# A change to a kernel

A Trainium2 kernel in raw Bass. Each change is traced through the code before it is run; then its result is given, and at the end why.

## The inputs

From the reference program:

~~~python
kernel_name = 'mk_metaformer_d2_conv_nhwc384_r4_b9c3c1'
~~~

The reference program's inputs, by name, type and shape:

~~~text
x: float32 [16, 32, 32, 96]
L0_conv_Wc: float32 [96, 96]
L0_conv_bc: float32 [96]
L0_conv_Wo: float32 [96, 96]
L0_conv_bo: float32 [96]
L0_conv_W1h: float32 [2, 96]
L0_conv_b1h: float32 [2]
L0_conv_W2h: float32 [1024, 8]
L0_conv_b2h: float32 [1024]
L0_conv_W1w: float32 [2, 96]
L0_conv_b1w: float32 [2]
L0_conv_W2w: float32 [1024, 8]
L0_conv_b2w: float32 [1024]
L0_ffn_gate_w: float32 [96, 4]
L0_ffn_gate_b: float32 [4]
L0_ffn_w1: float32 [4, 96, 384]
L0_ffn_b1: float32 [4, 384]
L0_ffn_w2: float32 [4, 384, 96]
L0_ffn_b2: float32 [4, 96]
L1_conv_W_in: float32 [96, 428]
L1_conv_W_conv: float32 [3, 3, 1, 224]
L1_conv_b_conv: float32 [224]
L1_conv_dt_bias: float32 [12]
L1_conv_A_log: float32 [12]
L1_conv_D_param: float32 [12]
L1_conv_gamma: float32 [192]
L1_conv_beta: float32 [192]
L1_conv_W_out: float32 [192, 96]
L1_ffn_gate_w: float32 [96, 4]
L1_ffn_gate_b: float32 [4]
L1_ffn_w1: float32 [4, 96, 384]
L1_ffn_b1: float32 [4, 384]
L1_ffn_w2: float32 [4, 384, 96]
L1_ffn_b2: float32 [4, 96]
~~~

## The kernel

This version passes the check below. Parts that the changes do not touch are left out, as marked.

~~~python
from contextlib import ExitStack
import concourse.bass as bass
from concourse import mybir
ALU = mybir.AluOpType
ACT = mybir.ActivationFunctionType
AX = mybir.AxisListType
F32 = mybir.dt.float32
F32R = mybir.dt.float32r
P = 128
IMG, SIDE, D = 16, 32, 96
PACK = P // SIDE
G = IMG // PACK
Q = 4
NQ = SIDE // Q
NT = G * NQ
BANK = 512
# ... lines 17 to 19 left out
NEXP, HID = 4, 384
NC = NEXP * HID // P
CPE = HID // P
INNER, NH, HD, NS = 192, 12, 16, 16
CONV = INNER + 2 * NS
XB = CONV + NS
TAPS = 9
CENTRE = TAPS // 2
# ... lines 28 to 33 left out
SLOTS = 2
CONVD = CONV + NH
PARTS = [0, 2 * SLOTS * Q * P, 3 * SLOTS * Q * P]
# ... lines 37 to 39 left out
SPLIT = max(SPLITS[-1], PARTS[-1])
# ... lines 41 to 54 left out
class Chain:
    def __init__(self, eng, sem):
        self.eng, self.sem, self.base, self.n = eng, sem, 0, 0
    def done(self, ins):
        ins.then_inc(self.sem, 1)
        self.n += 1
    def wait(self):
        self.eng.wait_ge(self.sem, self.base + self.n)
    def link(self, ins):
        self.done(ins)
        self.wait()
# ... lines 66 to 71 left out
def metaformer(nc, inp, out, stop=9):
    with ExitStack() as ctx:
        def sb(name, shape, dt=F32):
# ... lines 75 to 77 left out
        ps = ctx.enter_context(nc.psum_tensor("ps", [P, 8, BANK], F32))
        xr = sb("residual", [P, G, SIDE, D])
# ... lines 80 to 83 left out
        whole = consts[:, 3 * P:4 * P]
        tri = consts[:, 4 * P:4 * P + SIDE]
        lower = consts[:, 4 * P + SIDE:CONSTS].rearrange("p (a b) -> p a b", b=NEXP)
# ... lines 87 to 94 left out
        b2 = sb("b2", [D, NEXP])
        gw = sb("gw", [D + 1, NEXP])
        xn = sb("xn", [P, SIDE, D])
        rounded = sb("rounded", [P, 2, SPLIT], F32R)
        w1r, w2r, xtr, hidr, gwr = (rounded[:, :, a:b] for a, b in zip(SPLITS[:-1], SPLITS[1:]))
        w2r = w2r.rearrange("p s (c d) -> p s c d", d=D)
        hidr = hidr.rearrange("p s (r n) -> p s r n", r=RING)
        xtr = xtr.rearrange("p s (t n) -> p s t n", t=2)
        x3, rest, wtap, wrest, wright, wz = (rounded[:, :, a:b] for a, b in zip(PARTS[:-1], PARTS[1:]))
        x3 = x3.rearrange("p s (n k t) -> p s n k t", n=2, k=SLOTS)
        rest = rest[:, 0, :].rearrange("p (k t) -> p k t", k=SLOTS)
        wtap = wtap.rearrange("p s (n y c) -> p s n y c", n=2, y=ROWS3)
        wrest = wrest[:, 0, :].rearrange("p (y c) -> p y c", y=ROWS3)
# ... lines 108 to 114 stand in the diff
                n *= s
            ap = arena[:, top[0]:top[0] + n]
            top[0] += n
            assert top[0] <= ARENA, top[0]
            names = "abcd"[:len(shape)]
# ... lines 120 to 126 stand in the diff
        rhs0 = part(NV)
        w2z = part(2, SIDE * SIDE)
        xt0 = part(2 * BANK)
        vc = part(SIDE, NV)
        vh = part(SIDE, D)
        oh = part(SIDE, D)
        yb = part(2, 2 * SIDE)
        ywt = part(2 * SIDE)
        yt = part(2, P)
        row_max = part(SIDE)
        row_sum = part(SIDE)
        row_inv = part(SIDE)
# ... lines 139 to 145 stand in the diff
        gd = part(Q, NEXP)
        gth = part(Q, NEXP)
        gn = part(Q, NEXP)
        ge = part(Q, NEXP)
        gmask = part(Q, NEXP)
        gcmp = part(Q, NEXP, NEXP)
# ... lines 152 to 195 stand in the diff
        ones_set, prep_pe, prep_done = sem("ones_set"), sem("prep_pe"), sem("prep_done")
        stage_end, waited = sem("stage_end"), sem("waited")
        var_ready, rstd_ready = sem("var_ready"), sem("rstd_ready")
        m_ln, m_b01_pe, m_b01_ev = sem("m_ln"), sem("m_b01_pe"), sem("m_b01_ev")
        m_v_pe, m_v_ev, m_yb, m_yt_pe, m_yt_ev = (sem(n) for n in ("m_v_pe", "m_v_ev", "m_yb", "m_yt_pe", "m_yt_ev"))
        m_z_pe, m_sub, m_exp, m_at, m_w_pe, m_w_add = (sem(n) for n in ("m_z_pe", "m_sub", "m_exp", "m_at", "m_w_pe", "m_w_add"))
        ffn_sems = []
        for l in range(2):
            ffn_sems.append({n: sem(f"f{l}_{n}") for n in (
# ... lines 205 to 211 stand in the diff
        def experts_due(t, c, lag):
            first, last = (isinstance(t, int) and t == n for n in (0, NT - 1))
            for before in (0, 1):
                e, n = divmod(c - lag + NC * before, CPE)
                if n == CPE - 1 and 0 <= e < NEXP and not (before and (first or c >= NC)):
                    yield before, e
        def layer_norm(dve, ch, src, dst, n, width, which_eps, count, ready, part=None, own=None):
            if part != 1:
                row_stats(dve, ch, src, n, width, which_eps, own or token_norm)
            if part == 0:
                return
            _, mom, _, has_rstd = own or token_norm
            dve.wait_ge(has_rstd, count)
            mo = mom[:, :, 0:n]
            for r in range(n):
                i = dve.tensor_scalar(dst(r), src(r), mo[:, 0, r:r + 1], mo[:, 5, r:r + 1], ALU.subtract, ALU.mult)
# ... lines 228 to 230 left out
        y_norm = (stats_y, moments_y, s["var_y"], s["rstd_y"])
        def row_stats(dve, ch, src, n, width, which_eps, own):
            sums, mom, has_var, _ = own
            for r in range(n):
                i = dve.bn_stats(sums[:, r, :], src(r))
                ch.done(i)
            ch.wait()
            sv = sums[:, 0:n, :]
            mo = mom[:, :, 0:n]
            ch.done(dve.tensor_tensor(mo[:, 0, :], sv[:, :, 1], sv[:, :, 4], ALU.add))
            ch.done(dve.tensor_tensor(mo[:, 1, :], sv[:, :, 1], sv[:, :, 4], ALU.subtract))
# ... lines 242 to 245 left out
            dve.tensor_scalar(mo[:, 4, :], mo[:, 3, :], 1.0 / width, which_eps, ALU.mult, ALU.add).then_inc(has_var, 1)
        def rstd(pool, n, count, own=None):
# ... lines 248 to 250 left out
        LN_FFN0 = G
# ... lines 252 to 268 left out
        def quad(g, r, lag):
            i = row(g, r, lag)
            return None if i is None or i % Q else i // Q
        T_AHEAD, U_LAG = 3, 11
        BETWEEN = (T_AHEAD + U_LAG) // Q + 1
        def before_t(g, k):
            return g * (3 * NQ) + (k + 2 * (max(0, k - (BETWEEN - 1)) if isinstance(g, int) else k - (BETWEEN - 1)))
        def before_u(g, c):
            return g * (3 * NQ) + (2 * c + (min(c + BETWEEN, NT) if isinstance(g, int) else c + BETWEEN))
        @block.sync
        def _(sp_):
            sp_.dma_start(consts[:, :], inp["consts"]).then_inc(const_in, 16)
            for g in range(G):
                if g:
                    sp_.wait_ge(x_in, 64 * g)
                for b in range(PACK):
                    sp_.dma_start(xr[b * SIDE:(b + 1) * SIDE, g, :, :],
                                  inp["x"][g * PACK + b].rearrange("h w d -> w h d")).then_inc(x_in, 16)
                if g == 0:
                    sp_.dma_start(wc[0:D, 0:D], inp["Wc"]).then_inc(mix_in, 16)
                    sp_.dma_start(wc[0:D, D:D + 1], inp["bc"]).then_inc(mix_in, 16)
                    sp_.dma_start(wo_t[0:D, :], inp["WoT"]).then_inc(mix_in, 16)
                    sp_.dma_start(bo[D:D + 1, :], inp["bo"]).then_inc(mix_in, 16)
                    sp_.dma_start(rhs0[0:D + 1, 2 * D:NV], inp["W1T"]).then_inc(mix_in, 16)
                    sp_.wait_ge(ones_set, 1)
                    for m in range(2):
                        for c in range(SEG):
                            sp_.dma_start(w2z[8 * c:8 * c + 8, m, c * P:(c + 1) * P], inp["W2T"][m, c]).then_inc(mix_in, 16)
                        sp_.dma_start(w2z[64:65, m, :], inp["b2z"][m]).then_inc(mix_in, 16)
            def ffn_weights(l):
                w = inp["ffn"][l]
                sp_.dma_start(w1[0:D, :].rearrange("p (e h) -> p e h", h=HID), w["w1"].rearrange("e d h -> d e h")).then_inc(ffn_in, 16)
                sp_.dma_start(w1[D:D + 1, :], w["b1"]).then_inc(ffn_in, 16)
                sp_.dma_start(w2[:, :, :], w["w2"].rearrange("e (c p) d -> p (e c) d", p=P)).then_inc(ffn_in, 16)
                sp_.dma_start(b2[:, :], w["b2T"]).then_inc(ffn_in, 16)
                sp_.dma_start(gw[0:D, :], w["gate_w"]).then_inc(ffn_in, 16)
# ... lines 305 to 311 stand in the diff
                    sp_.dma_start(wtap0[D + n:D + n + 1, CENTRE, CONV:CONV + NH], inp["dt_bias"]).then_inc(ssm_in, 16)
                sp_.dma_start(winx[0:D, :], inp["Win_x"]).then_inc(ssm_in, 16)
                for n in range(2):
                    sp_.dma_start(wtap0[D + n:D + n + 1, CENTRE, 0:CONV], inp["b_conv"]).then_inc(ssm_in, 16)
                sp_.dma_start(wcv[0:D, :, :], inp["W_conv"].partition_broadcast(D)).then_inc(ssm_in, 16)
                sp_.dma_start(a_log, inp["A_log"].partition_broadcast(P)).then_inc(ssm_in, 16)
                sp_.dma_start(d_par, inp["D_param"].partition_broadcast(P)).then_inc(ssm_in, 16)
                sp_.dma_start(gamma[0:D, :], inp["gamma"]).then_inc(ssm_in, 16)
# ... lines 320 to 332 stand in the diff
            ch = Chain(pool, pool_chain)
            def ffn(f, ln_before):
                def tile(t, par=None):
                    par = t % 2 if par is None else par
                    last = isinstance(t, int) and t == NT - 1
                    for n, c in enumerate(POOL_CHUNKS):
                        pool.wait_ge(f["gelu"], t * NC + (c + 1))
                        r = c % RING
# ... lines 341 to 346 stand in the diff
            ch.link(pool.memset(yt[:, :, :], 1.0))
            pool.memset(w2z[:, :, :], 0.0).then_inc(ones_set, 1)
            with pool.Fori(0, G) as g:
                rstd(pool, SIDE, g + 1)
            if stop >= 2:
# ... lines 352 to 361 stand in the diff
                    need(pool, s["d_pe"], g * SIDE + (Q * c + i + 1 - Q))
# ... lines 363 to 368 stand in the diff
                def decayed(g, i):
                    pool.wait_ge(s["state"], g * SIDE + (i + 1))
                    if i % Q == 0:
                        pool.wait_ge(s["ex"], g * NQ + (i // Q + 1))
                    pool.tensor_tensor(st1[:, :, :], st[:, :, :],
                                       ex3[:, i // Q % 2, 2, i % Q, :].unsqueeze(2).to_broadcast([P, NH, HD]), ALU.mult).then_inc(s["s1"], 1)
                def step(g, r):
# ... lines 376 to 381 stand in the diff
                        steps_from(g, c, 1)
                        pool.wait_ge(s["w"], g * NQ + (c + 1))
                        scaled(c, xw, wdt[:, :, :], "xw")
                        scaled(c, xd, d_par.unsqueeze(1).to_broadcast([P, Q, NH]), "xd")
                    if (c := quad(g, r, 6)) is not None:
                        steps_from(g, c, 2)
                    if (c := quad(g, r, 7)) is not None:
                        steps_from(g, c, 3)
                    if (c := quad(g, r, 9)) is not None:
                        rstd(pool, Q, g * NQ + (c + 1), y_norm)
                    if (k := quad(g, r, -6)) is not None:
                        rstd(pool, Q, g * NQ + (LN_MIX1 + k + 1))
                steps_of_rows(pool, step)
            if stop >= 4:
                ffn(ffn_sems[1], LN_FFN1)
        @block.scalar
        def _(act):
            act.sem_inc(m_b01_ev, 2)
            with act.Fori(0, G) as g:
                def evacuate(k, dst):
                    act.wait_ge(m_b01_pe, g * (2 * NQ) + (k + 1))
                    act.copy(dst, bank(k % 2)[0:dst.shape[0], 0:dst.shape[1]]).then_inc(m_b01_ev, 1)
                evacuate(0, xt0[0:D, 0:BANK])
                for r in range(SIDE // 2):
                    q = r // 2 + 1
                    if r % 2 == 0 and q < NQ:
                        evacuate(q, xt0[0:D, q % 2 * BANK:(q % 2 + 1) * BANK])
# ... lines 409 to 438 left out
            if stop >= 2:
                act.wait_ge(stage_end, 1)
                act.wait_ge(ffn_in, 16 * 6)
                ffn(ffn_sems[0])
            if stop >= 3:
                act.wait_ge(ssm_in, 16 * 13)
                act.activation(a_exp, a_log, ACT.Exp).then_inc(act_chain, 1)
                act.sem_inc(s["b0_ev"], 1)
                act.wait_ge(prep_done, 2)
                def spread(g, k):
                    act.wait_ge(s["b0_pe"], before_t(g, k) + 1)
                    act.copy(x3[0:D, 0, 0, k % SLOTS, :], bank(0)[0:D, :]).then_inc(s["hi"], 1)
                def moved(dst, src, side):
                    dst, src = (a.rearrange("p s (a w) -> p s a w", w=SIDE) for a in (dst, src))
# ... lines 453 to 459 left out
                def shift_rest(g, k):
                    here = x3[:, :, 0, k % SLOTS, :]
                    moved(x3[third[3], :, 1, k % SLOTS, :], here[third[1]], 1)
                    for n, half in enumerate((0, 1, 0)):
                        ins = moved(rest[third[n], k % SLOTS, :].unsqueeze(1), here[third[2], half:half + 1], 1)
                    ins.then_inc(s["x3"], 1)
                def conv_tanh(g, i):
                    act.wait_ge(s["cv"], g * SIDE + (i + 1))
                    need(act, s["cv_ev"], g * SIDE + i)
                    act.activation(th[:, 0:CONV], bank(1 + i % 2)[:, 0:CONV], ACT.Tanh).then_inc(s["cv_th"], 1)
                def decays(g, c):
                    act.wait_ge(s["cs"], g * NQ + (c + 1))
                    act.activation(ex3[:, c % 2, :, :, :].rearrange("p a b c -> p (a b c)"), bank(7)[:, 0:3 * Q * NH], ACT.Exp).then_inc(s["ex"], 1)
                def pair_decay(g, i):
                    act.wait_ge(s["d_pe"], g * SIDE + (i + 1))
                    act.activation(ll[:, i % 2, :, :].rearrange("p a b -> p (a b)"), bank(4)[:, 0:NH * SIDE], ACT.Exp).then_inc(s["l"], 1)
                def z_tanh(g, q, n):
                    act.wait_ge(s["z_pe"], g * (2 * NQ) + (2 * q + n + 1))
                    need(act, s["z_ev"], g * (2 * NQ) + (2 * q + n))
                    act.activation(thz[0:D, :], bank(3)[0:D, :], ACT.Tanh).then_inc(s["z_th"], 1)
# ... lines 480 to 482 left out
                def step(g, r):
                    if (i := row(g, r, 0)) is not None:
                        conv_tanh(g, i)
                    if (k := quad(g, r, 1 - T_AHEAD)) is not None:
                        shift_rest(g, k)
                    if (c := quad(g, r, 5)) is not None:
                        decays(g, c)
                    if (c := quad(g, r, U_LAG)) is not None:
                        affine(g, c, 0)
                    if (q := quad(g, r, 4)) is not None:
                        z_tanh(g, q, 0)
                    if (q := quad(g, r, 5)) is not None:
                        z_tanh(g, q, 1)
                    if (c := quad(g, r, U_LAG)) is not None:
                        affine(g, c, 1)
                    if (k := quad(g, r, -T_AHEAD)) is not None:
                        spread(g, k)
                    if (i := row(g, r, 5)) is not None:
                        pair_decay(g, i)
                    if (k := quad(g, r, -T_AHEAD)) is not None:
                        shift_most(g, k)
                    if (q := quad(g, r, 3)) is not None:
# ... lines 505 to 507 left out
            if stop >= 4:
                act.wait_ge(stage_end, 3)
                act.wait_ge(ffn_in, 16 * 12)
                ffn(ffn_sems[1])
        @block.tensor
        def _(pe):
# ... lines 514 to 522 stand in the diff
                def bank01(k):
                    pe.wait_ge(m_b01_ev, g * (2 * NQ) + (k + 1))
                def to_columns(q):
                    pe.wait_ge(m_ln, g * NQ + (q + 1))
                    bank01(q)
                    for i in range(Q):
                        ins = pe.transpose(bank(q % 2)[0:D, i * P:(i + 1) * P], xn[:, Q * q + i, :], ident)
                    ins.then_inc(m_b01_pe, 1)
                to_columns(0)
                pe.wait_ge(m_w_add, g * NQ + NQ)
                for r in range(SIDE // 2):
# ... lines 534 to 536 left out
                            to_columns(q + 1)
                        pe.wait_ge(m_b01_ev, g * (2 * NQ) + (2 + q + 1))
                    if r >= 2:
                        pe.wait_ge(m_v_ev, g * (SIDE // 2) + (r - 1))
                    for i in range(2):
                        h = 2 * r + i
# ... lines 543 to 549 stand in the diff
                pe.wait_ge(m_yt_ev, g + 1)
                for m in range(2):
                    for n in range(2):
                        ins = pe.matmul(bank(6 - 2 * m + n), yt[0:65, m, :], w2z[0:65, m, n * BANK:(n + 1) * BANK], start=True, stop=True)
                    ins.then_inc(m_z_pe, 1)
                for m in range(2):
                    pe.wait_ge(m_at, g * 2 + (m + 1))
                    for q in range(NQ):
                        if m == 0:
# ... lines 559 to 565 stand in the diff
                                pb = slice(b * SIDE, (b + 1) * SIDE)
                                val = vh[pb, w, :] if m == 0 else vc[pb, w, 0:D]
                                ins = pe.matmul(bank(2 * m + q % 2)[pb, i * D:(i + 1) * D], at[pb, m, :, w], val, start=True, stop=True)
                        ins.then_inc(m_b01_pe if m == 0 else m_w_pe, 1)
            def product(dst, left, right, start=True, stop=True):
                pe.matmul(dst, left[0], right[0], start=start, stop=False)
                pe.matmul(dst, left[1], right[0], start=False, stop=False)
                return pe.matmul(dst, left[0], right[1], start=False, stop=stop)
            def halves(a):
                return a[:, 0], a[:, 1]
            def ffn(f):
                def x_in_columns(t):
                    pe.wait_ge(f["ln"], t + 1)
                    need(pe, f["xt"], t)
                    for i in range(Q):
                        ins = pe.transpose(bank(4)[0:D, i * P:(i + 1) * P], xn4[:, i, :], ident)
                    ins.then_inc(f["xt_pe"], 1)
                def y_in_rows(t, e):
                    pe.wait_ge(f["y_ev"], t * NEXP + (e + 1))
                    need(pe, f["comb"], t * NEXP + (e - 1))
                    for i in range(Q):
                        ins = pe.transpose(bank(6 + e % 2)[:, i * D:(i + 1) * D], yte[0:D, e % 2, i * P:(i + 1) * P], ident[0:D, 0:D])
                    ins.then_inc(f["yt_pe"], 1)
# ... lines 589 to 598 left out
                def tile(t, par=None):
# ... lines 600 to 604 left out
                    for c in range(2 * NC if last else NC):
                        if c < NC:
                            up(t, par, c)
                        if c == 0:
                            for i in range(Q):
                                ins = product(bank(5)[:, i * NEXP:(i + 1) * NEXP], halves(xtr[0:D + 1, :, par, i * P:(i + 1) * P]), halves(gwr[0:D + 1, :, :]))
                            ins.then_inc(f["gate_pe"], 1)
# ... lines 612 to 620 left out
            if stop >= 2:
                pe.wait_ge(stage_end, 1)
                ffn(ffn_sems[0])
            if stop >= 3:
                pe.wait_ge(prep_done, 2)
                def to_columns(g, k):
                    pe.wait_ge(s["ln"], g * NQ + (k + 1))
                    pe.wait_ge(s["b0_ev"], before_t(g, k) + 1)
                    for i in range(Q):
                        ins = pe.transpose(bank(0)[0:D, i * P:(i + 1) * P], xn[:, k % 2 * Q + i, :], ident)
                    ins.then_inc(s["b0_pe"], 1)
                def conv(g, i):
# ... lines 633 to 639 left out
                    dst = bank(1 + i % 2)
                    for y in rows:
                        slot = (h + y) // Q % SLOTS
                        tokens = slice((h + y) % Q * P, ((h + y) % Q + 1) * P)
                        c = CONV if y else CONVD
                        for n in range(2):
                            for x_part, w_part in ((0, 0), (0, 1), (1, 0)):
                                pe.matmul(dst[:, 0:c], x3[:, x_part, n, slot, tokens], wtap[:, w_part, n, y + 1, 0:c],
                                          start=(y == 0 and n == x_part == w_part == 0), stop=False)
                        k = D if y else D + 2
                        ins = pe.matmul(dst[:, 0:c], rest[0:k, slot, tokens], wrest[0:k, y + 1, 0:c], start=False, stop=(y == rows[-1]))
                    ins.then_inc(s["cv"], 1)
                def z_columns(g, q, n):
                    need(pe, s["z_ev"], g * (2 * NQ) + (2 * q + n))
                    if n == 0:
                        need(pe, s["o_add"], g * NQ + (q - 2))
                    product(bank(3)[0:D, :], halves(wz[0:D, :, n, :]), halves(x3[0:D, :, 0, q % SLOTS, :])).then_inc(s["z_pe"], 1)
                def sums(g, c):
                    pe.wait_ge(s["a"], g * NQ + (c + 1))
                    a = av[:, c % 2, :, :].rearrange("p a b -> p (a b)")
                    for n, w in enumerate((upto, later, whole)):
                        ins = pe.matmul(bank(7)[:, n * Q * NH:(n + 1) * Q * NH], w, a, start=True, stop=True)
                    ins.then_inc(s["cs"], 1)
                def pairs(g, i):
# ... lines 664 to 674 stand in the diff
                    c, j = i // Q, i % Q
                    if j == 0:
                        pe.wait_ge(s["xdt"], g * NQ + (c + 1))
# ... lines 678 to 687 stand in the diff
                            ins = pe.matmul(bank(5)[pb, n * HD:(n + 1) * HD], mm[pb, i % 2, n, :], xdt[pb, c % 2, j, n, :], start=True, stop=True)
# ... lines 689 to 699 stand in the diff
                    for i in range(Q):
                        ins = pe.transpose(bank(0)[0:D, i * P:(i + 1) * P], u4[:, i, n * D:(n + 1) * D], ident)
                    ins.then_inc(s["b0_pe"], 1)
                def project(g, c):
                    pe.wait_ge(s["gate"], g * NQ + (c + 1))
                    last = 2 * (c + 3)
                    pe.wait_ge(s["z_ev"], g * (2 * NQ) + (min(last, 2 * NT) if isinstance(g, int) else last))
                    for i in range(Q):
                        for n in range(2):
                            ins = pe.matmul(bank(3)[:, i * D:(i + 1) * D], g4[0:D, n, i * P:(i + 1) * P], wout[0:D, n, :], start=(n == 0), stop=(n == 1))
                    ins.then_inc(s["o_pe"], 1)
                def step(g, r):
                    if (i := row(g, r, 0)) is not None:
                        conv(g, i)
                    if (c := quad(g, r, U_LAG)) is not None:
                        u_columns(g, c, 0)
                    if (q := quad(g, r, 4)) is not None:
                        z_columns(g, q, 0)
                    if (q := quad(g, r, 5)) is not None:
                        z_columns(g, q, 1)
                    if (k := quad(g, r, -T_AHEAD)) is not None:
# ... lines 721 to 723 left out
                    if (c := quad(g, r, 5)) is not None:
                        sums(g, c)
                    if (c := quad(g, r, U_LAG)) is not None:
                        u_columns(g, c, 1)
                    if (c := quad(g, r, 14)) is not None:
# ... lines 729 to 732 left out
            if stop >= 4:
                pe.wait_ge(stage_end, 3)
                ffn(ffn_sems[1])
            pe.wait_ge(waited, held[0])
        def split(dve, ch, src, dst):
            ch.link(dve.tensor_copy(dst[:, 0], src))
            return dve.tensor_tensor(dst[:, 1], src, dst[:, 0].bitcast(F32), ALU.subtract)
        def mixer1(dve, ch):
# ... lines 741 to 751 stand in the diff
            for n in range(2):
                ch.done(split(dve, ch, by_row[:, :, 1 - n, 0:CONV], wtap[0:D, :, n, :, 0:CONV]))
            ch.done(split(dve, ch, by_row[:, 1, 1, CONV:CONVD], wtap[0:D, :, 0, 1, CONV:CONVD]))
            ch.link(split(dve, ch, by_row[:, :, 2, 0:CONV], wright[0:D]))
            third = [slice(n * SIDE, (n + 1) * SIDE) for n in range(4)]
            for n in range(2):
                ch.done(dve.tensor_copy(wtap[third[3], :, n, :, 0:CONV], wright[third[n]].bitcast(F32)))
            for n, half in enumerate((0, 0, 1)):
                ch.done(dve.tensor_copy(wrest[third[n], :, 0:CONV], wright[third[2], half].bitcast(F32)))
            bias, parts, picked = wtap0[D:D + 2, CENTRE, :], wrest[D:D + 2, 1, :], wtap0[D:D + 2, 0, :]
            ch.link(dve.tensor_copy(parts, bias))
            ch.link(dve.tensor_tensor(picked, bias, parts.bitcast(F32), ALU.subtract))
            ch.link(dve.tensor_scalar(picked, picked, ident[D:D + 2, D + 1:D + 2], None, ALU.mult))
            ch.link(dve.scalar_tensor_tensor(parts, parts.bitcast(F32), ident[D:D + 2, D:D + 1], picked, ALU.mult, ALU.add))
            dve.sem_inc(prep_done, 1)
            dve.memset(st[:, :, :], 0.0).then_inc(s["state"], 1)
            def conv_silu(g, i):
                b = bank(1 + i % 2)
                dve.wait_ge(s["cv_th"], g * SIDE + (i + 1))
                ch.done(dve.tensor_copy(dtr[:, i // Q % 2, i % Q, :], b[:, CONV:CONV + NH]))
                dve.scalar_tensor_tensor(xbc[:, i // Q % 2, i % Q, 0:CONV], th[:, 0:CONV], 1.0, b[:, 0:CONV], ALU.add, ALU.mult).then_inc(s["cv_ev"], 1)
            def weigh(g, c):
                dve.wait_ge(s["ex"], g * NQ + (c + 1))
                dve.tensor_tensor(wdt[:, :, :], dt[:, c % 2, :, :], ex3[:, c % 2, 1, :, :], ALU.mult).then_inc(s["w"], 1)
            def attend(g, i):
                dve.wait_ge(s["l"], g * SIDE + (i + 1))
                ch.link(dve.tensor_tensor(gmk, bank(4)[:, NH * SIDE:NH * SIDE + SIDE], tri, ALU.mult))
                dve.tensor_tensor(mm[:, i % 2, :, :], ll[:, i % 2, :, :], gmk.unsqueeze(1).to_broadcast([P, NH, SIDE]), ALU.mult).then_inc(s["m"], 1)
            def gather(g, i):
                c, j = i // Q, i % Q
                y = yy[:, c % 2, j, :].rearrange("p (h e) -> p h e", e=HD)
                heads = bank(5)[:, 0:2 * INNER].rearrange("p (a h e) -> p a h e", a=2, e=HD)
                dve.wait_ge(s["y_pe"], g * SIDE + (i + 1))
                ch.link(dve.tensor_tensor(y, heads[:, 1], ex3[:, c % 2, 0, j, :].unsqueeze(2).to_broadcast([P, NH, HD]), ALU.mult))
                dve.tensor_tensor(y, y, heads[:, 0], ALU.add).then_inc(s["y"], 1)
                dve.wait_ge(s["s1"], g * SIDE + (i + 1))
                dve.wait_ge(s["ds_pe"], g * SIDE + (i + 1))
                if i % SIDE == SIDE - 1:
                    dve.memset(st[:, :, :], 0.0).then_inc(s["state"], 1)
                else:
                    dve.tensor_tensor(st[:, :, :], st1[:, :, :], bank(6)[:, 0:INNER].rearrange("p (h e) -> p h e", e=HD), ALU.add).then_inc(s["state"], 1)
                if j == 0:
                    dve.wait_ge(s["xd"], g * NQ + (c + 1))
                dve.wait_ge(s["y"], g * SIDE + (i + 1))
                ch.done(dve.tensor_tensor(y, y, xd[:, c % 2, j, :, :], ALU.add))
            flat = lambda a: a.rearrange("p a b -> p (a b)")
            def time_steps_begin(g, q):
                x = flat(dtr[:, q % 2, :, :])
                ch.wait()
# ... lines 801 to 807 stand in the diff
                u, r, r2, p = sp[:, 1, :], sp[:, 2, :], sp[:, 3, :], sp[:, 4, :]
                ch.link(dve.tensor_scalar(r, u, 2.0, None, ALU.add))
                ch.link(dve.reciprocal(r, r))
                ch.link(dve.tensor_tensor(r, r, u, ALU.mult))
                ch.link(dve.tensor_tensor(r2, r, r, ALU.mult))
                ch.link(dve.tensor_scalar(p, r2, 1.0 / 15, None, ALU.mult))
                for k in (13, 11, 9, 7, 5, 3):
                    ch.link(dve.scalar_tensor_tensor(p, p, 1.0 / k, r2, ALU.add, ALU.mult))
                ch.link(dve.scalar_tensor_tensor(p, p, 1.0, r, ALU.add, ALU.mult))
                ch.link(dve.scalar_tensor_tensor(flat(dt[:, q % 2, :, :]), p, 2.0, sp[:, 5, :], ALU.mult, ALU.add))
                dve.tensor_tensor(av[:, q % 2, :, :], dt[:, q % 2, :, :], neg_a.unsqueeze(1).to_broadcast([P, Q, NH]), ALU.mult).then_inc(s["a"], 1)
# ... lines 819 to 821 left out
            def z_silu(g, q, n):
                dve.wait_ge(s["z_th"], g * (2 * NQ) + (2 * q + n + 1))
                need(dve, s["gate"], g * NQ + (q - 1))
                dve.scalar_tensor_tensor(szt[0:D, q % 2, n, :], thz[0:D, :], 1.0, bank(3)[0:D, :], ALU.add, ALU.mult).then_inc(s["z_ev"], 1)
            def gate(g, c):
                dve.wait_ge(s["b0_ev"], before_u(g, c) + 3)
                dve.wait_ge(s["z_ev"], g * (2 * NQ) + (2 * c + 2))
                ch.done(dve.tensor_tensor(g4[0:D, 0, :], g4[0:D, 0, :], szt[0:D, c % 2, 0, :], ALU.mult))
                dve.tensor_tensor(g4[0:D, 1, :], g4[0:D, 1, :], szt[0:D, c % 2, 1, :], ALU.mult).then_inc(s["gate"], 1)
# ... lines 831 to 833 left out
            def add_output(g, c):
                dve.wait_ge(s["o_pe"], g * NQ + (c + 1))
                rows = quad_rows(g, c)
                dve.tensor_tensor(rows, rows, bank(3)[:, 0:Q * D].rearrange("p (a b) -> p a b", b=D), ALU.add).then_inc(s["o_add"], 1)
            def norm_y(g, c, part):
                if part == 0:
                    ch.wait()
                layer_norm(dve, ch, lambda n: yy[:, c % 2, n, :], lambda n: u4[:, n, :], Q, INNER, 1e-5, g * NQ + (c + 1), s["u"], part, y_norm)
            def norm_x(g, k, part):
                layer_norm(dve, ch, lambda n: quad_rows(g, k)[:, n, :], lambda n: xn[:, k % 2 * Q + n, :], Q, D, 1e-6, g * NQ + (LN_MIX1 + k + 1), s["ln"], part)
            def step(g, r):
                ch.wait()
                if (c := quad(g, r, 12)) is not None:
                    gate(g, c)
                if (i := row(g, r, 0)) is not None:
                    conv_silu(g, i)
                if (c := quad(g, r, 10)) is not None:
                    norm_y(g, c, 1)
                if (k := quad(g, r, -5)) is not None:
                    norm_x(g, k, 1)
                if (c := quad(g, r, 5)) is not None:
# ... lines 855 to 862 stand in the diff
                    z_silu(g, q, 1)
                if (k := quad(g, r, -T_AHEAD)) is not None:
                    low(g, k)
                if (c := quad(g, r, 14)) is not None:
# ... lines 867 to 872 stand in the diff
                    norm_x(g, k, 0)
                if (q := quad(g, r, 3)) is not None:
                    time_steps_begin(g, q)
            steps_of_rows(dve, step, lambda g: ch.enter(g, SSMC), lambda: ch.leave(G - 1, SSMC))
            dve.wait_ge(s["o_add"], G * NQ)
        @block.vector
        def _(dve):
            ch = Chain(dve, dve_chain)
            ch.done(dve.memset(xt0[D:D + 1, :], 1.0))
            ch.done(dve.memset(rhs0[D:D + 1, 0:D], 0.0))
            dve.wait_ge(mix_in, 16 * 23)
            ch.done(dve.tensor_copy(rhs0[0:D, 0:D], wo_t[0:D, :]))
            dve.wait_ge(prep_pe, 1)
            ch.done(dve.tensor_copy(rhs0[0:D, D:2 * D], bank(5)[0:D, 0:D]))
            ch.wait()
            dve.tensor_tensor(rhs0[D:D + 1, D:2 * D], bank(5)[D:D + 1, 0:D], bo[D:D + 1, :], ALU.add).then_inc(prep_done, 1)
            dve.sem_inc(m_w_add, NQ)
            def normalise(g):
                dve.wait_ge(x_in, g * 64 + 64)
                layer_norm(dve, ch, lambda r: xr[:, g, r, :], lambda r: xn[:, r, :], SIDE, D, 1e-6, g + 1, m_ln)
            def group(g):
                dve.wait_ge(m_v_ev, g * (SIDE // 2) + SIDE // 2)
                ch.done(dve.tensor_copy(yb[:, 0, :].rearrange("p (e h) -> p e h", e=2), vc[:, :, 2 * D:2 * D + 2].rearrange("p h e -> p e h")))
                ch.link(dve.tensor_copy(yb[:, 1, :].rearrange("p (e h) -> p e h", e=2), vc[:, :, 2 * D + 2:NV].rearrange("p h e -> p e h")))
                dve.transpose(ywt, yb[:, 1, :]).then_inc(m_yb, 1)
                ch.done(dve.transpose(vh[:, :, :].rearrange("p w d -> p d w"), vc[:, :, 0:D].rearrange("p h d -> p d h")))
                ch.done(dve.tensor_tensor(xr[:, g, :, :], xr[:, g, :, :], vc[:, :, D:2 * D], ALU.add))
                for m in range(2):
# ... lines 901 to 903 left out
                    dve.tensor_tensor(sc[:, :, :], z, row_max.unsqueeze(2).to_broadcast([P, SIDE, SIDE]), ALU.subtract).then_inc(m_sub, 1)
# ... lines 905 to 909 left out
                ch.wait()
# ... lines 911 to 926 left out
            def ffn(f, ln_before):
# ... lines 928 to 931 left out
                def combine(t, par, e):
                    dve.wait_ge(f["yt_pe"], t * NEXP + (e + 1))
                    need(dve, f["comb"], t * NEXP + e)
                    for i in range(Q):
                        row = token_rows(t)[:, i, :]
                        ins = dve.scalar_tensor_tensor(row, bank(6 + e % 2)[:, i * D:(i + 1) * D], gm[:, par, i, e:e + 1], row, ALU.mult, ALU.add)
                    ins.then_inc(f["comb"], 1)
# ... lines 939 to 945 left out
                def gate_rank(t):
                    dve.wait_ge(f["gate_d"], t + 1)
                    other = gd[:, :, :].unsqueeze(2).to_broadcast([P, Q, NEXP, NEXP])
                    own = gd[:, :, :].unsqueeze(3).to_broadcast([P, Q, NEXP, NEXP])
# ... lines 950 to 970 left out
                def tile(t, par=None):
# ... lines 972 to 975 left out
                    for c in range(2 * NC if last else NC):
# ... lines 977 to 993 left out
                        for before, e in experts_due(t, c, LAG + 3):
                            if e == 0:
                                ch.wait()
# ... lines 997 to 1003 left out
                dve.wait_ge(stage_end, 1 if ln_before == LN_FFN0 else 3)
                dve.wait_ge(ffn_in, 96 if ln_before == LN_FFN0 else 192)
# ... lines 1006 to 1014 left out
                dve.wait_ge(f["comb"], NT * NEXP)
            dve.sem_inc(stage_end, 1)
            if stop >= 2:
                ffn(ffn_sems[0], LN_FFN0)
                dve.sem_inc(stage_end, 1)
            if stop >= 3:
                mixer1(dve, ch)
                dve.sem_inc(stage_end, 1)
            if stop >= 4:
                ffn(ffn_sems[1], LN_FFN1)
                dve.sem_inc(stage_end, 1)
# ... lines 1026 to 1034 left out
    one = k // SIDE == l // SIDE
# ... lines 1036 to 1067 left out
~~~

## The check

Each version is built for the chip and then run in the instruction-level simulator with its race detector on. The run must end, and the outputs must be finite and agree with the reference within bounds. A version can fail by a data race, a semaphore race, a deadlock, NaN or inf, wrong values, a read of memory that it has not written, or a refusal by the build. The simulator fills memory that was never written with NaN and refuses most reads of bytes that still belong to an earlier tile. The race detector takes semaphore waits and drains, with what follows from them, as order. Queue order serves between TensorE's matmuls and transposes, except in the row-tile case below; on another engine it does not order a compute instruction's write after an earlier compute instruction's read, whatever the distance. It also counts as data races, when nothing orders them, two engines on one PSUM bank and 32-partition quadrant, reads included; two matmuls from different row tiles of one tiling mode into one bank and quadrant; and two Pool instructions in which different Q7 cores both read or both write the same 16 partitions, the cores being counted from each operand's start partition. A wait on an engine's compute instruction covers its earlier compute instructions. Most reads of SBUF or PSUM bytes last written under another tensor's name are refused, padding included.

## Change 1, to the kernel above

~~~diff
--- before.py
+++ after.py
@@ -108,7 +108,7 @@
         wright = wright.rearrange("p s (y c) -> p s y c", y=ROWS3)
         wz = wz.rearrange("p s (n d) -> p s n d", n=2)
         arena = sb("arena", [P, ARENA])
-        top = [0]; tops = []
+        top = [0]
         def part(*shape):
             n = 1
             for s in shape:
@@ -120,7 +120,7 @@
             if len(shape) == 1:
                 return ap
             return ap.rearrange(f"p ({' '.join(names)}) -> p {' '.join(names)}", **dict(zip(names[1:], shape[1:])))
-        tops.append(top[0]); top[0] = 0
+        top[0] = 0
         wc = part(D + 1)
         wo_t = part(D)
         bo = part(D)
@@ -139,7 +139,7 @@
         sc = part(SIDE, SIDE)
         at = part(2, SIDE, SIDE)
         ohw = vh
-        tops.append(top[0]); top[0] = 0
+        top[0] = 0
         xn4 = part(Q, D)
         hid = part(RING, BANK)
         yte = part(2, BANK)
@@ -152,44 +152,50 @@
         geq = part(Q, NEXP, NEXP)
         gcol = part(4, Q)
         gm = part(2, Q, NEXP)
-        tops.append(top[0]); top[0] = 0
-        xbc = part(2, Q, XB)
-        after = top[0]
+        prep = top[0]
         wz0 = part(2, D)
         winx = part(CONV)
         wcv = part(TAPS, CONV)
         wtap0 = part(TAPS, CONVD)
         a_log = part(NH)
         a_exp = part(NH)
-        top[0] = after
-        szt = part(2, 2, BANK)
-        rr = part(Q, NH, SIDE)
-        yy = part(2, Q, INNER)
-        dtr = part(2, Q, NH)
-        th = part(BANK)
-        thz = part(BANK)
+        keep = top[0]
         neg_a = part(NH)
         d_par = part(NH)
         gamma = part(2)
         beta = part(2)
         wout = part(2, D)
+        rest_of_arena = top[0]
+        top[0] = 0
+        xbc = part(2, Q, XB)
+        szt = part(2, 2, BANK)
+        yy = part(2, Q, INNER)
+        dtr = part(2, Q, NH)
+        th = part(CONV)
+        thz = part(BANK)
+        ll = part(2, NH, SIDE)
+        mm = part(2, NH, SIDE)
+        gmk = part(SIDE)
+        st = part(NH, HD)
+        st1 = part(NH, HD)
+        u4 = part(Q, INNER)
+        assert 2 * Q * XB <= prep and top[0] <= keep
+        top[0] = rest_of_arena
         sp = part(6, Q * NH)
         dt = part(2, Q, NH)
         av = part(2, Q, NH)
         ex3 = part(2, 3, Q, NH)
         wdt = part(Q, NH)
-        ll = part(2, NH, SIDE)
-        gmk = part(SIDE)
-        mm = part(2, NH, SIDE)
-        bt = part(2, Q, SIDE)
+        bt = part(Q, SIDE)
+        b_apart = part(2, Q, P)
         ct = part(2, Q, SIDE)
         xdt = part(2, Q, NH, HD)
         xw = part(2, Q, NH, HD)
         xd = part(2, Q, NH, HD)
-        st = part(NH, HD)
-        st1 = part(NH, HD)
-        u4 = part(Q, INNER)
         g4 = part(2, BANK)
+        rr = part(Q, NH, SIDE)
+        spare = xn[:, 2 * Q:, :].rearrange("p a b -> p (a b)")
+        b_rows, c_apart = (spare[:, n * 2 * Q * P:(n + 1) * 2 * Q * P].rearrange("p (k q t) -> p k q t", k=2, q=Q) for n in range(2))
         const_in, mix_in, ffn_in, x_in = sem("const_in"), sem("mix_in"), sem("ffn_in"), sem("x_in")
         ssm_in, x_out = sem("ssm_in"), sem("x_out")
         dve_chain, pool_chain, act_chain = sem("dve_chain"), sem("pool_chain"), sem("act_chain")
@@ -205,7 +211,7 @@
                 "ln", "xt_pe", "xt", "gate_pe", "gate_d", "tanh", "up", "gelu", "low", "low_pool", "down", "y_ev", "yt_pe", "comb")})
         s = {n: sem("s_" + n) for n in (
             "ln", "b0_pe", "b0_ev", "hi", "x3", "cv", "cv_th", "cv_ev", "z_pe", "z_th", "z_ev", "raw", "exp_dt", "a", "cs", "ex",
-            "w", "bt", "r", "xdt", "xw", "xd", "d_pe", "l", "m", "y_pe", "y", "ds_pe", "s1", "state", "u", "gate", "o_pe", "o_add", "var_y", "rstd_y")}
+            "w", "folded", "bt", "apart", "r", "xdt", "xw", "xd", "d_pe", "l", "m", "y_pe", "y", "ds_pe", "s1", "state", "u", "gate", "o_pe", "o_add", "var_y", "rstd_y")}
         block = ctx.enter_context(nc.Block())
         def bank(b, n=1):
             return ps[:, b:b + n, :].rearrange("p a b -> p (a b)")
@@ -305,7 +311,7 @@
                 sp_.dma_start(gw[D:D + 1, :], w["gate_b"]).then_inc(ffn_in, 16)
             ffn_weights(0)
             if stop >= 3:
-                sp_.wait_ge(stage_end, 2)
+                sp_.wait_ge(stage_end, 1)
                 sp_.dma_start(wz0[0:D, :, :], inp["Win_z"]).then_inc(ssm_in, 16)
                 sp_.dma_start(wtap0[0:D, CENTRE, CONV:CONV + NH], inp["Win_dt"]).then_inc(ssm_in, 16)
                 for n in range(2):
@@ -320,13 +326,19 @@
                 sp_.dma_start(beta[0:D, :], inp["beta"]).then_inc(ssm_in, 16)
                 sp_.dma_start(wout[0:D, :, :], inp["W_out"]).then_inc(ssm_in, 16)
             if stop >= 4:
+                sp_.wait_ge(stage_end, 2)
                 ffn_weights(1)
-            sp_.wait_ge(stage_end, stop if stop < 4 else 4)
+            if stop < 4:
+                sp_.wait_ge(stage_end, stop)
             sp_.wait_ge(ffn_in, 96)
             for g in range(G):
+                if stop >= 4:
+                    sp_.wait_ge(ffn_sems[1]["comb"], (g + 1) * NQ * NEXP)
                 for b in range(PACK):
                     sp_.dma_start(out[g * PACK + b].rearrange("h w d -> w h d"),
                                   xr[b * SIDE:(b + 1) * SIDE, g, :, :]).then_inc(x_out, 16)
+            if stop >= 4:
+                sp_.wait_ge(stage_end, 4)
             sp_.wait_ge(x_out, 16 * IMG)
         @block.gpsimd
         def _(pool):
@@ -341,6 +353,18 @@
                         pool.tensor_tensor(hidr[:, 1, r, :], hid[:, r, :], hidr[:, 0, r, :].bitcast(F32), ALU.subtract).then_inc(f["low_pool"], 1)
                         if n == 0 and not last:
                             rstd(pool, Q, t + (ln_before + 2))
+                        if ln_before == LN_FFN0 and isinstance(t, int) and t == NT - 2:
+                            fold(n)
+                def fold(n):
+                    if n == 0:
+                        pool.wait_ge(ssm_in, 16 * 13)
+                        ch.link(pool.tensor_scalar(winx[0:D, :], winx[0:D, :], 0.5, None, ALU.mult))
+                        ch.done(pool.tensor_scalar(wz0[0:D, :, :], wz0[0:D, :, :], 0.5, None, ALU.mult))
+                    for t in range(2 * n, min(2 * n + 2, TAPS)):
+                        ch.done(pool.tensor_tensor(wtap0[0:D, t, 0:CONV], winx[0:D, :], wcv[0:D, t, :], ALU.mult))
+                    if 2 * n < TAPS <= 2 * n + 2:
+                        ch.wait()
+                        pool.sem_inc(s["folded"], 1)
                 rstd(pool, Q, ln_before + 1)
                 tiles(pool, tile)
             ch.done(pool.memset(half_neg[:, :], -0.5))
@@ -352,10 +376,13 @@
                 ffn(ffn_sems[0], LN_FFN0)
             if stop >= 3:
                 pool.wait_ge(stage_end, 2)
-                ch.done(pool.memset(rounded[:, :, 0:PARTS[4]].bitcast(F32), 0.0))
+                pool.memset(rounded[:, :, PARTS[2]:PARTS[4]].bitcast(F32), 0.0).then_inc(ones_set, 1)
+                ch.done(pool.memset(rounded[:, :, 0:PARTS[2]].bitcast(F32), 0.0))
+                ch.done(pool.memset(b_rows, 0.0))
                 ch.link(pool.memset(xbc[:, :, :, CONV:XB], 0.0))
                 pool.memset(rest[D:D + 2, :, :].bitcast(F32), 1.0).then_inc(ones_set, 1)
                 pool.wait_ge(prep_done, 2)
+                pool.wait_ge(ones_set, 3)
                 def steps_from(g, c, i):
                     if i == 0:
                         pool.wait_ge(s["a"], g * NQ + (c + 1))
@@ -363,6 +390,16 @@
                     pool.tensor_tensor(
                         rr[:, i, :, :], av[:, c % 2, i, :].unsqueeze(2).to_broadcast([P, NH, SIDE]),
                         tri.unsqueeze(1).to_broadcast([P, NH, SIDE]), ALU.mult).then_inc(s["r"], 1)
+                def images_apart(g, c):
+                    pool.wait_ge(s["bt"], g * NQ + (c + 1))
+                    own = whole.rearrange("p (b n) -> p b n", b=PACK).unsqueeze(1)
+                    def spread(dst, src, n):
+                        dst = dst.rearrange("p q (b n) -> p q b n", b=PACK)[:, :, :, 0:n]
+                        shape = [P, Q, PACK, n]
+                        return pool.tensor_tensor(dst, src.unsqueeze(2).to_broadcast(shape), own[:, :, :, 0:n].to_broadcast(shape), ALU.mult)
+                    spread(b_apart[:, c % 2], bt[:, :, :], SIDE)
+                    spread(c_apart[:, c % 2], ct[:, c % 2], SIDE)
+                    spread(b_rows[:, c % 2], xbc[:, c % 2, :, INNER:INNER + NS], NS).then_inc(s["apart"], 1)
                 def scaled(c, dst, by, done):
                     xs = xbc[:, c % 2, :, 0:INNER].rearrange("p q (h e) -> p q h e", e=HD)
                     pool.tensor_tensor(dst[:, c % 2], xs, by.unsqueeze(3).to_broadcast([P, Q, NH, HD]), ALU.mult).then_inc(s[done], 1)
@@ -376,6 +413,7 @@
                     if (i := row(g, r, 6)) is not None:
                         decayed(g, i)
                     if (c := quad(g, r, 4)) is not None:
+                        images_apart(g, c)
                         steps_from(g, c, 0)
                         scaled(c, xdt, dt[:, c % 2, :, :], "xdt")
                     if (c := quad(g, r, 5)) is not None:
@@ -514,9 +552,9 @@
             pe.wait_ge(const_in, 16)
             pe.wait_ge(mix_in, 16 * 23)
             held = [0]
-            def apart(g, rounds=G - 1):
+            def apart():
                 pe.sem_inc(waited, 1)
-                held[0] += 1 if isinstance(g, int) else rounds
+                held[0] += G
             pe.matmul(bank(5)[0:D + 1, 0:D], wc[0:D, 0:D + 1], wo_t[0:D, :], start=True, stop=True).then_inc(prep_pe, 1)
             pe.wait_ge(prep_done, 1)
             with pe.Fori(0, G) as g:
@@ -543,7 +581,7 @@
                         ins = pe.matmul(bank(2 + r % 2)[:, i * 256:i * 256 + NV], xt0[0:D + 1, h % (2 * Q) * P:(h % (2 * Q) + 1) * P], rhs0[0:D + 1, :], start=True, stop=True)
                     ins.then_inc(m_v_pe, 1)
                 pe.wait_ge(m_yb, g + 1)
-                apart(g, G)
+                apart()
                 for m, src in enumerate((yb[:, 0, :], ywt)):
                     ins = pe.transpose(bank(4)[0:64, m * P:(m + 1) * P], src, ident)
                 ins.then_inc(m_yt_pe, 1)
@@ -559,7 +597,7 @@
                             bank01(NQ + q)
                         elif q >= 2:
                             pe.wait_ge(m_w_add, g * NQ + (NQ + q - 1))
-                        apart(g, G)
+                        apart()
                         for i in range(Q):
                             w = Q * q + i
                             for b in range(PACK):
@@ -664,11 +702,8 @@
                     c = i // Q
                     need(pe, s["m"], g * SIDE + i)
                     if i % Q == 0:
-                        pe.wait_ge(s["bt"], g * NQ + (c + 1))
-                    apart(g)
-                    for b in range(PACK):
-                        pb = slice(b * SIDE, b * SIDE + NS)
-                        pe.matmul(bank(4)[b * SIDE:(b + 1) * SIDE, NH * SIDE:NH * SIDE + SIDE], bt[pb, c % 2, i % Q, :], ct[pb, c % 2, i % Q, :], start=True, stop=True)
+                        pe.wait_ge(s["apart"], g * NQ + (c + 1))
+                    pe.matmul(bank(4)[:, NH * SIDE:NH * SIDE + SIDE], b_apart[:, c % 2, i % Q, :], ct[:, c % 2, i % Q, :], start=True, stop=True)
                     pe.wait_ge(s["r"], g * SIDE + (i + 1))
                     pe.matmul(bank(4)[:, 0:NH * SIDE], later, rr[:, i % Q, :, :].rearrange("p a b -> p (a b)"), start=True, stop=True).then_inc(s["d_pe"], 1)
                 def scan(g, i):
@@ -678,10 +713,7 @@
                     need(pe, s["y"], g * SIDE + i)
                     pe.wait_ge(s["m"], g * SIDE + (i + 1))
                     pe.wait_ge(s["state"], g * SIDE + (i + 1))
-                    apart(g)
-                    for b in range(PACK):
-                        pb = slice(b * SIDE, b * SIDE + NS)
-                        pe.matmul(bank(5)[b * SIDE:(b + 1) * SIDE, INNER:2 * INNER], ct[pb, c % 2, j, :], st[pb, :, :].rearrange("p a b -> p (a b)"), start=True, stop=True)
+                    pe.matmul(bank(5)[:, INNER:2 * INNER], c_apart[:, c % 2, j, :], st[:, :, :].rearrange("p a b -> p (a b)"), start=True, stop=True)
                     for n in range(NH):
                         for b in range(PACK):
                             pb = slice(b * SIDE, (b + 1) * SIDE)
@@ -689,11 +721,7 @@
                     ins.then_inc(s["y_pe"], 1)
                     if j == 0:
                         pe.wait_ge(s["xw"], g * NQ + (c + 1))
-                        apart(g)
-                    for b in range(PACK):
-                        pb = slice(b * SIDE, (b + 1) * SIDE)
-                        ins = pe.matmul(bank(6)[pb, 0:INNER], xbc[pb, c % 2, j, INNER:INNER + 2 * NS], xw[pb, c % 2, j, :, :].rearrange("p a b -> p (a b)"), start=True, stop=True)
-                    ins.then_inc(s["ds_pe"], 1)
+                    pe.matmul(bank(6)[:, 0:INNER], b_rows[:, c % 2, j, :], xw[:, c % 2, j, :, :].rearrange("p a b -> p (a b)"), start=True, stop=True).then_inc(s["ds_pe"], 1)
                 def u_columns(g, c, n):
                     pe.wait_ge(s["u"], g * NQ + (c + 1))
                     pe.wait_ge(s["b0_ev"], before_u(g, c) + (n + 1))
@@ -741,11 +769,8 @@
             dve.wait_ge(ssm_in, 16 * 13)
             dve.wait_ge(act_chain, 1)
             ch.done(dve.tensor_scalar(neg_a, a_exp, -1.0, None, ALU.mult))
-            ch.done(dve.tensor_scalar(wz0[0:D, :, :], wz0[0:D, :, :], 0.5, None, ALU.mult))
             ch.done(dve.tensor_scalar(wtap0[D:D + 2, CENTRE, 0:CONV], wtap0[D:D + 2, CENTRE, 0:CONV], 0.5, None, ALU.mult))
-            for t in range(TAPS):
-                ch.done(dve.scalar_tensor_tensor(wtap0[0:D, t, 0:CONV], winx[0:D, :], 0.5, wcv[0:D, t, :], ALU.mult, ALU.mult))
-            ch.wait()
+            dve.wait_ge(s["folded"], 1)
             dve.wait_ge(ones_set, 2)
             ch.done(split(dve, ch, wz0[0:D, :, :], wz[0:D]))
             by_row = wtap0[0:D].rearrange("p (y x) c -> p y x c", y=ROWS3)
@@ -801,7 +826,7 @@
                 dve.scalar_tensor_tensor(sp[:, 0, :], x, -1.0, x, ALU.mult, ALU.max).then_inc(s["raw"], 1)
                 ch.done(dve.tensor_scalar(sp[:, 5, :], x, 0.0, None, ALU.max))
                 dve.wait_ge(s["cv_ev"], g * SIDE + (Q * q + Q))
-                ch.done(dve.transpose(bt[:, q % 2, :, :], xbc[:, q % 2, :, INNER:INNER + SIDE]))
+                ch.done(dve.transpose(bt[:, :, :], xbc[:, q % 2, :, INNER:INNER + SIDE]))
                 dve.transpose(ct[:, q % 2, :, :], xbc[:, q % 2, :, INNER + NS:INNER + NS + SIDE]).then_inc(s["bt"], 1)
             def time_steps(g, q):
                 dve.wait_ge(s["exp_dt"], g * NQ + (q + 1))
@@ -855,8 +880,6 @@
                     weigh(g, c)
                 if (q := quad(g, r, 4)) is not None:
                     z_silu(g, q, 0)
-                if (q := quad(g, r, 4)) is not None:
-                    time_steps(g, q)
                 if (i := row(g, r, 6)) is not None:
                     gather(g, i)
                 if (q := quad(g, r, 5)) is not None:
@@ -867,6 +890,8 @@
                     add_output(g, c)
                 if (i := row(g, r, 5)) is not None:
                     attend(g, i)
+                if (q := quad(g, r, 4)) is not None:
+                    time_steps(g, q)
                 if (c := quad(g, r, 9)) is not None:
                     norm_y(g, c, 0)
                 if (k := quad(g, r, -6)) is not None:
~~~

### Trace

1. Hunks, in order.
- `tops` bookkeeping goes.
- Arena: `wz0`..`a_exp` move to `prep`, past the FFN parts; `neg_a`..`wout` to `keep`; `xbc`..`u4` start at 0; `bt` becomes single; `b_apart` is new; `b_rows`, `c_apart` are views of `xn[:, 2 * Q:, :]`.
- New semaphores `folded`, `apart`.
- SP: SSM loads wait for `stage_end` 1; `ffn_weights(1)` for 2; stores wait on `comb` per group.
- Pool: `fold(n)` takes the weight folding; a new `ones_set` increment; memset of `b_rows`; wait `ones_set` 3; `images_apart`.
- PE: `apart()` adds G; `pairs` and `scan` use 128-partition matmuls into banks 4, 5, 6.
- DVE: folding removed, `ch.wait()` replaced by `wait_ge(s["folded"], 1)`; `bt` single; `time_steps` moves after `attend`.

2. Shapes. `spare` holds 24·96 = 2304 floats; two views of 2·4·128 = 1024 fit. `norm_x` writes `xn` rows 0..7 only, so no overlap. The assert: `xbc` 1920, `szt` 2048, `yy` 1536, `dtr` 96, `th` 224, `thz` 512, `ll` 768, `mm` 768, `gmk` 32, `st`, `st1` 384, `u4` 768: 9056. `keep` − `prep` = 192 + 224 + 2016 + 2124 + 24 = 4580; `prep` includes `RING`·512 + 384 + 1024 and more, so RING ≥ 6 meets it. RING and ARENA are left out; the totals cannot be formed.

3. Early SSM loads. Can they hit live mixer-0 bytes? They wait for `stage_end` 1, raised by DVE after mixer 0, and lie past the FFN parts. FFN0 does not touch them. Can mixer-1 buffers overwrite prep bytes still being read? Pool's `xbc` memset stays below `prep` by the assert. The `st` memset follows the last `ch.link` of the prep, and the other engines wait for `prep_done` 2.

4. `ones_set`. Increments: 1 (`w2z`), 2 (`rounded[PARTS[2]:PARTS[4]]`), 3 (`rest` ones). Could DVE's wait for 2 pass early? The third increment sits behind `ch.link(pool.memset(xbc...))`, which covers the second, so 2 means `wtap`/`wrest` are zeroed. DVE's prep writes `wtap`, `wrest` and further parts from `PARTS[2]` up. The zeroing of `x3`/`rest` reaches PE and ACT through Pool's `wait_ge(ones_set, 3)`, `rstd` → `norm_x` → `s["ln"]` → `b0_pe` → `spread`. The loop order is in `steps_of_rows`, left out.

5. `fold`. At t = 30, n = 0 waits `ssm_in` 208 (thirteen loads: 1+1+2+1+2+1+1+1+1+1+1 = 13). `winx` is linked before its readers. n = 0..4 cover taps 0..8; at n = 4, 8 < 9 ≤ 10, then `ch.wait()` and `folded`. This needs five `POOL_CHUNKS` and an integer t = 30; both are in left-out lines. All operands start at partition 0, in SBUF. In Pool's `ffn`, `ch` is used only in the static tile, so its count holds.

6. The removed DVE `ch.wait()`. It covered `neg_a` and the halving of `wtap0[D:D + 2, CENTRE]`. Is either read stale? `ch.link` inside the first `split` waits for the whole chain count, including both, before `bias` or `neg_a` is read.

7. Stores. Group g waits for `comb` (g+1)·8·4 = 32, 64, 96, 128; the last equals `NT * NEXP`. Each `comb` increment is on the last DVE write of that expert to that tile's rows. The moved `stage_end` 2 wait still precedes `ffn_weights(1)`.

8. `held`. Remaining `apart()` calls: 1 + 2·8 = 17 per trip, 4 trips, 68 both sides.

9. Values. `whole` is the same-image mask as used by `sums`; the lines that fill `consts` are left out. `b_apart[k, b·32+n] = bt[k, n]·own`. The contraction now runs over all 32 rows per image: rows 0..15 of `bt` are B, 16..31 are C; rows 0..15 of `ct` are C, rows 16..31 come from `xbc[..., CONV:XB]`, zeroed. The extra terms vanish. For `c_apart`, rows 16..31 are zero against `st` rows 16..31, which get zero because `b_rows` columns 16..31 per image stay memset. Sums match.

10. Single `bt`. Quad 0: DVE writes at r = 3, Pool reads at r = 4 after `s["bt"]` 1. Quad 1 is written at r = 7. Is that write ordered after Pool's read? `apart` 1 → PE `pairs(0)` → `d_pe` → `l` → DVE `attend(0)` at r = 5. The increment is on the last spread and covers the earlier ones. Closed; the same chain holds for any quad.

11. Overwriting `b_apart`, `c_apart`, `b_rows` in slot c % 2 at r = 4c+4. Readers: `pairs`, `scan` of rows 4c−8..4c−5. Pool's `decayed(4c−2)` in the same step waits for `state` 4c−1, raised in `gather(4c−3)` after `ds_pe` of row 4c−3; queue order on PE covers earlier rows. For c = 2: `state` 7, `ds_pe` 6, rows 0..3 done. The first Pool write of `c_apart` follows `stage_end` 2, long after mixer 0 read `xn`.

12. Pool cores. All three spreads read and write from partition 0 over 128 partitions. The `b_rows` memset is covered by the following `ch.link`. Pool's read of `xbc` follows `s["bt"]`, which follows `cv_ev`; its next overwrite at r = 4c+8 follows `attend(4c)`.

13. `time_steps` moved. At r = 4c+4 it now follows `gather(4c−2)` and `attend(4c−1)`. Cycle? Those need `d_pe` of row 4c−1 and `scan(4c−2)`, issued by PE in this step. PE's `sums(c)` waits on `a` only at r = 4c+5. Pool waits on `a` in `steps_from(c, 0)` after `decayed(4c−2)` has raised `s1` and `r` for row 4c−1 was raised at r = 4c+3. ACT's `pair_decay(4c−1)` precedes nothing needing `a`. No cycle. `weigh(c)` at r = 4c+5 still reaches `dt` through `ex`. `time_steps_begin(c+1)` rewrites `sp` at r = 4c+7 after `ch.wait()`.

14. PSUM, with three `apart(g)` removed. In `scan`, a full-array matmul writes bank 5 columns 192..383 on all quadrants, then with no wait the 32-row matmuls write columns 0..191. The Trainium skill, PSUM — Partial Sum Buffer, reports collisions between different row tiles of one tiling mode; the check counts the same. A 128-row matmul and a 32-row one are different modes, and each small matmul b keeps quadrant b. `start=True` clears bits only; nothing accumulates. Bank 6 waits lie in left-out lines; `gather(i−1)`'s read is covered by `wait_ge(s["state"], i + 1)`. Bank 4 is covered by `need(pe, s["m"], ...)`.

15. Weighing. No certain fault is found. The riskiest new accesses are the single `bt`, closed by `pe.wait_ge(s["apart"], ...)` through `attend`, and the mixed-mode writes to bank 5, allowed by PE queue order. Arena size and `POOL_CHUNKS` stay unseen. The forecast is a pass.

Verdict before the run: it passes the check (chance of passing: 66 in 100).

### Result

The version passed the check.

## Why change 1 passed

A near version failed with a data race:

~~~text
RaceCondition: Serialization hazard (Pool instruction with Q7 core 0 reading SBUF partitions 96-111 then Pool instruction with Q7 core 6 reading SBUF partitions 96-111): the earlier instruction is Pool instruction #232 and engine Pool is only synchronized with Pool instructions through #230 when the current instruction issues; two Q7 cores both reading, or both writing, the same 16 SBUF partitions at the same time can corrupt data and hang the Pool engine (seen on trn2 hardware). Make the Pool engine wait for the earlier instruction's completion before it issues the current one.
Earlier instruction:
[cut]
~~~

From that version to this one:

~~~diff
--- before.py
+++ after.py
@@ -361,5 +361,4 @@
                         ch.link(pool.tensor_scalar(winx[0:D, :], winx[0:D, :], 0.5, None, ALU.mult))
                         ch.done(pool.tensor_scalar(wz0[0:D, :, :], wz0[0:D, :, :], 0.5, None, ALU.mult))
-                        ch.done(pool.tensor_scalar(wtap0[D:D + 2, CENTRE, 0:CONV], wtap0[D:D + 2, CENTRE, 0:CONV], 0.5, None, ALU.mult))
                     for t in range(2 * n, min(2 * n + 2, TAPS)):
                         ch.done(pool.tensor_tensor(wtap0[0:D, t, 0:CONV], winx[0:D, :], wcv[0:D, t, :], ALU.mult))
@@ -771,4 +770,5 @@
             dve.wait_ge(act_chain, 1)
             ch.done(dve.tensor_scalar(neg_a, a_exp, -1.0, None, ALU.mult))
+            ch.done(dve.tensor_scalar(wtap0[D:D + 2, CENTRE, 0:CONV], wtap0[D:D + 2, CENTRE, 0:CONV], 0.5, None, ALU.mult))
             dve.wait_ge(s["folded"], 1)
             dve.wait_ge(ones_set, 2)
~~~

The risk lay in moving weight folding into Pool's `fold`. The check states the rule and the message repeats it: two Pool instructions race when nothing orders them and different Q7 cores both read, or both write, the same 16 partitions; the check adds that cores are counted from each operand's start partition.

The near version halved `wtap0[D:D + 2, CENTRE, 0:CONV]` on Pool. D = 96, so core 0 read the group 96-111. It carried only `ch.done`, and the next `ch.wait()` in `fold` comes at n = 4, so later Pool instructions could issue before it completed. A later instruction spanning 128 partitions from partition 0 reads 96-111 with core 6 (6·16 = 96). The message does not name it. It is likely the next `hidr[:, 1, r, :]` subtraction, since the taps on `0:D` end at partition 95, and `rstd` runs before `fold(0)` in tile 30 and not at all in the last tile.

This version keeps the halving on DVE. Every operand in `fold` is sliced `0:D`, so core k stays on partitions 16k..16k+15. The first `ch.link` in `split` covers the halving before `bias` is read.

The Trainium skill, GPSIMD Engine Reference, warns of stale cross-core reads after a write. The message says that the hazard was seen on trn2 hardware; no run of either version on the chip is shown.

The trace in hindsight. The forecast was right. Step 5 decided it: "All operands start at partition 0", with step 6 covering the DVE halving. Step 11 stands: for c = 2 the readers of that slot are quad 0's rows 0..3, and `decayed(6)` waits for `state` 7, which is raised after `ds_pe` 6. Step 13 is false as worded in "precedes nothing needing `a`": `decays(c)` follows `pair_decay(4c−1)` on ACT at r = 4c+5 and needs `a` through `cs`; the argument needs only that nothing waiting for that `a` comes before it, which holds. Step 14 is false in "Bank 6 waits lie in left-out lines": `scan` is printed whole, and its `state` wait is the wait for bank 6. Neither changes the verdict. Steps 2, 4, 5, 9 and 13 rested on left-out lines. The pass settles the arena size, the assert, `fold` reaching n = 4, and the mixed-mode bank 5 writes under the checker. Step 12 did not examine Pool's `rest[D:D + 2, :, :]` memset at partition 96, which `ch.link` and `wait_ge(ones_set, 3)` fence.

To carry over. When work moves onto Pool, check the start partition of each operand: one starting at 96 next to an unwaited instruction spanning those partitions from 0 is a race under the check when both read, or both write, those partitions.
